# A change to a kernel

A Trainium2 kernel in raw Bass. Each change is traced through the code before it is run; then its result is given, and at the end why.

## The inputs

From the reference program:

~~~python
kernel_name = 'mk_adaln_d2_jaxref_r4_fc2bb1'
~~~

The reference program's inputs, by name, type and shape:

~~~text
L0_attn_x: float32 [4, 1024, 256]
L0_attn_wq_w: float32 [256, 256]
L0_attn_wq_b: float32 [256]
L0_attn_wk_w: float32 [256, 256]
L0_attn_wk_b: float32 [256]
L0_attn_wv_w: float32 [256, 256]
L0_attn_wv_b: float32 [256]
L0_attn_wo_w: float32 [256, 256]
L0_attn_wo_b: float32 [256]
L0_attn_qn_w: float32 [16]
L0_attn_kn_w: float32 [16]
L0_ffn_gate_v: float32 [8, 256]
L0_ffn_gate_g: float32 [8]
L0_ffn_gate_b: float32 [8]
L0_ffn_w1_v: float32 [8, 1024, 256]
L0_ffn_w1_g: float32 [8, 1024]
L0_ffn_b1: float32 [8, 1024]
L0_ffn_w2_v: float32 [8, 256, 1024]
L0_ffn_w2_g: float32 [8, 256]
L0_ffn_b2: float32 [8, 256]
L0_c: float32 [4, 256]
L0_wmod: float32 [256, 1536]
L1_attn_Wqkv: float32 [256, 768]
L1_attn_bqkv: float32 [768]
L1_attn_Wproj: float32 [256, 256]
L1_attn_bproj: float32 [256]
L1_ffn_ln_g: float32 [256]
L1_ffn_ln_b: float32 [256]
L1_ffn_rW: float32 [256, 8]
L1_ffn_rb: float32 [8]
L1_ffn_W1: float32 [8, 256, 512]
L1_ffn_b1: float32 [8, 512]
L1_ffn_W2: float32 [8, 512, 256]
L1_ffn_b2: float32 [8, 256]
L1_c: float32 [4, 256]
L1_wmod: float32 [256, 1536]
~~~

## The kernel

This version passes the check below. Parts that the changes do not touch are left out, as marked.

~~~python
from contextlib import ExitStack
import numpy as np
import concourse.bass as bass
from concourse import mybir
ACT = mybir.ActivationFunctionType
ALU = mybir.AluOpType
AX = mybir.AxisListType
F32 = mybir.dt.float32
BF16 = mybir.dt.bfloat16
F16 = mybir.dt.float16
U32 = mybir.dt.uint32
I32 = mybir.dt.int32
P = 128
B, L, D = 4, 1024, 256
N_TOK = B * L
TILES = N_TOK // P
TPB = L // P
DC = D // P
HEADS, HD = 16, 16
# ... lines 20 to 22 left out
EXPERTS = 8
ROWS = 256
XT = 2 * N_TOK // ROWS + EXPERTS
EPS = 1e-5
NEG = -1e30
SLOTS = 6
KROWS = SLOTS * HD
KAUG = KROWS + 3
QK = 4
HALF = 512
HT = HALF // P
def constants():
# ... lines 35 to 48 left out
    ang = (np.arange(L, dtype=np.float32)[None, :] * inv[(r % HD) // 2][:, None]).astype(np.float32)
# ... lines 50 to 52 left out
class Program:
# ... lines 54 to 56 left out
    def sb(self, ctx, name, shape, dt=F32):
        return ctx.enter_context(self.nc.sbuf_tensor(name, shape, dt))
    def ps(self, ctx, name, shape, dt=F32):
        return ctx.enter_context(self.nc.psum_tensor(name, shape, dt))
    def sem(self, ctx, name):
        handle = ctx.enter_context(self.nc.semaphore(name))
        ctx.callback(lambda: self.nc.gpsimd.sem_clear(handle))
        return handle
# ... lines 65 to 80 left out
    def resident(self, ctx):
        self.x = self.sb(ctx, "x_res", [P, TILES, D])
        self.ident = self.sb(ctx, "ident", [P, P])
# ... lines 84 to 87 left out
        self.mod_col = self.sb(ctx, "mod_col", [P, 2, 12, B])
# ... lines 89 to 91 left out
        self.mod_d = nc.dram_tensor("mod_d", (P, 2, 4, B, D), F32, kind="Internal").ap()
        self.parts_d = nc.dram_tensor("parts_d", (2, 3, QK * P, N_TOK), BF16, kind="Internal").ap()
        self.v_d = nc.dram_tensor("v_d", (2, N_TOK, 2 * D), F32, kind="Internal").ap()
    def setup(self):
        nc, d = self.nc, self.dram
        with ExitStack() as ctx:
            cT = self.sb(ctx, "cT", [P, 2, DC, B])
            sT = self.sb(ctx, "sT", [P, 2, DC, B])
            sgm = self.sb(ctx, "sgm", [P, 2, DC, B])
            sbc = self.sb(ctx, "sbc", [P, 2, DC, B, P])
# ... lines 102 to 104 left out
            mod_row = self.sb(ctx, "mod_row", [P, 2, 4, B, D])
# ... lines 106 to 121 left out
            with nc.Block() as block:
                @block.sync
                def _(sp):
# ... lines 125 to 129 left out
                    sp.dma_start(self.ident[:, :], d["c_ident"]).then_inc(const_in, 16)
# ... lines 131 to 138 left out
                def _(pool):
                    pool.memset(ones[:, :], 1.0).then_inc(ones_set, 1)
                    pool.wait_ge(const_in, 48)
                    pool.tensor_copy(self.ident_bf[:, :], self.ident[:, :]).then_inc(cast, 1)
                    pool.tensor_copy(self.ident_h[:, :], self.ident[:, :]).then_inc(cast, 1)
# ... lines 144 to 150 left out
                def _(dve):
                    dve.wait_ge(sig, 1)
                    nc.vector.tensor_tensor(sT[:, :, :, :], cT[:, :, :, :], sgm[:, :, :, :], ALU.mult).then_inc(silu, 1)
                    dve.wait_ge(silu, 1)
                    dve.wait_ge(ones_set, 1)
                    for l in range(2):
                        for c in range(DC):
                            for b in range(B):
                                nc.vector.tensor_scalar(sbc[:, l, c, b, :], ones[:, :], sT[:, l, c, b:b + 1], None, ALU.mult).then_inc(spread, 1)
                    for l in range(2):
                        dve.wait_ge(col_mm, l + 1)
                        cols = pcol[:, l, 0:12 * B].rearrange("p (m b) -> p m b", b=B)
                        nc.vector.tensor_copy(self.mod_col[:, l, :, :], cols).then_inc(mod_ch, 1)
                        dve.wait_ge(mod_ch, 2 * l + 1)
                        ca = self.mod_col[:, l, :, :].rearrange("p (g six) b -> p g six b", six=6)[:, :, 2:4, :]
                        nc.vector.tensor_scalar(ca, ca, 1.0, None, ALU.add).then_inc(mod_ch, 1)
                    n = 0
                    for l in range(2):
                        for kind in range(4):
                            for bp in range(B // 2):
# ... lines 171 to 173 left out
                                if kind >= 2:
                                    nc.vector.tensor_scalar(dst, src, float(kind - 2), None, ALU.add).then_inc(row_ev, 1)
                                else:
                                    dve.wait_ge(row_ev, n)
                                    m = 4 + 3 * (l * 4 + kind * 2 + bp)
                                    nc.vector.tensor_scalar(gtmp[:, :, :], src, 0.0, 2.0, ALU.is_ge, ALU.mult).then_inc(mod_ch, 1)
                                    dve.wait_ge(mod_ch, m + 1)
                                    nc.vector.tensor_scalar(gtmp[:, :, :], gtmp[:, :, :], -1.0, None, ALU.add).then_inc(mod_ch, 1)
                                    dve.wait_ge(mod_ch, m + 2)
                                    nc.vector.tensor_tensor(dst, gtmp[:, :, :], src, ALU.mult).then_inc(mod_ch, 1)
                                    dve.wait_ge(mod_ch, m + 3)
                                    nc.vector.scalar_tensor_tensor(out=dst, in0=dst, scalar=0.25, in1=gtmp[:, :, :], op0=ALU.max, op1=ALU.mult).then_inc(row_ev, 1)
                                n += 1
                @block.tensor
                def _(pe):
                    pe.wait_ge(silu, 1)
                    for l in range(2):
                        for m in range(12):
                            for c in range(DC):
                                mm = nc.tensor.matmul(pcol[:, l, m * B:(m + 1) * B], wmod[:, l, c, m * P:(m + 1) * P], sT[:, l, c, :],
                                                      start=(c == 0), stop=(c == DC - 1))
                        mm.then_inc(col_mm, 1)
                    pe.wait_ge(spread, 2 * DC * B)
                    n = 0
                    for l in range(2):
                        for kind, at in enumerate((2, 5, 3, 4)):
                            for bp in range(B // 2):
                                if n >= 4:
                                    pe.wait_ge(row_ev, n - 3)
                                for bb in range(2):
                                    for c in range(DC):
                                        mm = nc.tensor.matmul(prow[:, n % 4, bb * D:(bb + 1) * D], sbc[:, l, c, 2 * bp + bb, :],
                                                              wmod[:, l, c, at * D:(at + 1) * D], start=(c == 0), stop=(c == DC - 1))
                                mm.then_inc(row_mm, 1)
                                n += 1
    def project(self, layer):
        nc, d = self.nc, self.dram
        rope = layer == 1
        with ExitStack() as ctx:
# ... lines 213 to 253 stand in the diff
                    with nc.allow_non_contiguous_dma(reason="bias and norm columns"):
                        if rope:
                            sp.dma_start(w[:, :, :], d["L1_attn_Wqkv"].rearrange("(c p) n -> p c n", p=P)).then_inc(w_in, 16)
                            sp.dma_start(bias[:, :], d["L1_attn_bqkv"][0:2 * D].rearrange("(c p) -> p c", p=P)).then_inc(w_in, 16)
                            sp.dma_start(bv[:, :], d["L1_attn_bqkv"][2 * D:3 * D].partition_broadcast(P)).then_inc(w_in, 16)
                            sp.dma_start(cs[:, :, :], d["c_rope"]).then_inc(w_in, 16)
                            sp.dma_start(aux[:, :], d["c_swap"]).then_inc(w_in, 16)
                        else:
                            for j, n in enumerate("qkv"):
                                sp.dma_start(w[:, :, j * D:(j + 1) * D], d[f"L0_attn_w{n}_wT"].rearrange("(c p) n -> p c n", p=P)).then_inc(w_in, 16)
                            for j, n in enumerate("qk"):
                                sp.dma_start(bias[:, 2 * j:2 * j + 2], d[f"L0_attn_w{n}_b"].rearrange("(c p) -> p c", p=P)).then_inc(w_in, 16)
                            sp.dma_start(bv[:, :], d["L0_attn_wv_b"].partition_broadcast(P)).then_inc(w_in, 16)
# ... lines 267 to 414 stand in the diff
            if layer == 0:
                ks = list(range(max(0, i - 1), i + 1))
                for h0 in range(0, HG, 4 // len(ks)):
                    out.append((i, range(h0, h0 + 4 // len(ks)), ks, 0))
            else:
                n = i + 1
                per = 4 if n == 1 else 2 if n == 2 else 1
                for h0 in range(0, HG, per):
                    out.append((i, range(h0, h0 + per), list(range(0, min(n, 4))), 0))
                    if n > 4:
                        out.append((i, range(h0, h0 + per), list(range(4, n)), 1))
        return out
    def exp_units(self, layer):
        out = []
        for c in range(2):
            unit = []
            for j in range(TPB):
                lo, hi = j, (TPB if layer else j + 2)
                lo, hi = max(lo, 4 * c), min(hi, 4 * c + 4)
                if lo < hi:
                    unit.append((j, (lo - 4 * c) * P, (hi - 4 * c) * P))
            out.append(unit)
        return out
    def attend(self, layer):
        nc = self.nc
        with ExitStack() as ctx:
            T = f"a{layer}_"
            SETS = 4
            sb = lambda n, s, t=F32: self.sb(ctx, T + n, s, t)
            sem = lambda n: self.sem(ctx, T + n)
            Ks = [sb(f"Ks{i}", [KAUG, HG, L], BF16) for i in range(SETS)]
            Qs = [sb(f"Qs{i}", [KAUG, HG, L], BF16) for i in range(SETS)]
            V4 = [sb(f"V4{i}", [P, TPB, HG, 2 * HD]) for i in range(SETS)]
            NP = 4
            probs = sb("probs", [P, NP, 2, HALF])
            mx = sb("mx", [P, 2, HG, TPB])
            nm = sb("nm", [P, HG * TPB])
            nmr = sb("nmr", [HG * TPB, P])
            nmp = sb("nmp", [HG * TPB, 3, P], BF16)
            oT = sb("oT", [P, HALF])
# ... lines 455 to 475 left out
            def load(sp, par, b, hg):
                pd = self.parts_d[layer]
                row = lambda base: bass.ds(hg * (HG * HD) + base, HG * HD)
                for dst, base, slots in ((Qs[par], 0, SLOT_Q), (Ks[par], D, SLOT_K)):
                    for s, part in enumerate(slots):
                        src = pd[part, row(base), bass.ds(b * L, L)].rearrange("(g e) n -> e g n", e=HD)
                        sp.dma_start(dst[s * HD:(s + 1) * HD, :, :], src).then_inc(kq_in[par], 16)
                vsrc = self.v_d[layer][bass.ds(b * L, L), bass.ds(hg * (HG * 2 * HD), HG * 2 * HD)].rearrange("(t p) n -> p t n", p=P)
# ... lines 484 to 488 left out
            def pe_max(pe, par, s, u):
                i, hs, ks, part = maxu[u]
# ... lines 491 to 493 left out
                for n, h in enumerate(hs):
                    o = n * cols
                    diag = i in ks
                    mm = nc.tensor.matmul(pmx[:, u % 2, o:o + cols], Qs[par][0:KROWS, h, i * P:(i + 1) * P],
                                          Ks[par][0:KROWS, h, ks[0] * P:ks[0] * P + cols], start=True, stop=not diag, skip_group_check=True)
                    if diag and layer:
                        mm = nc.tensor.matmul(pmx[:, u % 2, o + cols - P:o + cols], self.ident_bf[:, :], mask[:, 0, :], start=False, stop=True, skip_group_check=True)
                    elif diag:
                        mm = nc.tensor.matmul(pmx[:, u % 2, o:o + cols], self.ident_bf[:, :], mask[:, 0, 2 * P - cols:2 * P], start=False, stop=True, skip_group_check=True)
                mm.then_inc(s_done, 1)
            def pe_nmT(pe, s):
                pe.wait_ge(nm_ready, s + 1)
                nc.tensor.transpose(pms[0:HG * TPB, 0:P], nm[:, :], self.ident[:, :]).then_inc(nmT_done, 1)
            def pe_st(pe, par, s, u):
# ... lines 508 to 510 left out
                for hh in range(2):
                    h = 2 * pr + hh
                    out = pst[:, 2 * (u % 2) + hh, :]
                    g0, g1 = c * HALF + q0, c * HALF + q1
                    diag = j * P - c * HALF if layer else q0
                    masked = (0 <= diag) if layer else True
                    mm = nc.tensor.matmul(out[:, q0:q1], Ks[par][:, h, j * P:(j + 1) * P], Qs[par][:, h, g0:g1], start=True, stop=not masked, skip_group_check=True)
                    if masked and layer:
                        mm = nc.tensor.matmul(out[:, diag:diag + P], self.ident_bf[:, :], mask[:, 1, :], start=False, stop=True, skip_group_check=True)
                    elif masked:
                        m0 = g0 - j * P
                        mm = nc.tensor.matmul(out[:, q0:q1], self.ident_bf[:, :], mask[:, 1, m0:m0 + q1 - q0], start=False, stop=True, skip_group_check=True)
                mm.then_inc(st_done, 1)
            def pe_pv(pe, par, s, v):
# ... lines 525 to 528 left out
                for h in range(HG):
                    mm = nc.tensor.matmul(pacc[32 * h:32 * h + 32, q0:q1], V4[par][:, j, h, :], probs[:, (2 * v + h // 2) % NP, h % 2, q0:q1],
                                          start=(k == 0), stop=(k == len(halves[c]) - 1), skip_group_check=True)
                mm.then_inc(pv_done, 1)
            def pe_oT(pe, s, c):
                pe.wait_ge(acc_out, 2 * s + c + 1)
                for t in range(4):
                    tr = nc.tensor.transpose(pms[:, t * P:(t + 1) * P], oT[:, t * P:(t + 1) * P], self.ident[:, :])
                tr.then_inc(oT_done, 1)
            seq = []
            for v in range(NV):
                seq += [("st", 2 * v), ("st", 2 * v + 1)]
                if v:
                    seq.append(("pv", v - 1))
                if v == len(halves[0]) + 1:
                    seq.append(("oT", 0))
            seq.append(("pv", NV - 1))
# ... lines 546 to 556 left out
            def pe_body(pe, par, s, maxes):
                for kind, a in plan:
                    if kind == "st":
                        pe_st(pe, par, s, a)
                    elif kind == "pv":
                        pe_pv(pe, par, s, a)
                    elif kind == "oT":
# ... lines 564 to 567 left out
                    elif maxes and kind == "max":
                        pe_max(pe, (par + 1) % SETS, s + 1, a)
                    elif maxes and kind == "nmT":
                        pe.wait_ge(norm_done, 2 * s + 2)
                        pe_nmT(pe, s + 1)
            def dve_max(dve, s, u):
                i, hs, ks, part = maxu[u]
# ... lines 575 to 577 left out
                nc.vector.tensor_reduce(mx[:, part, hs[0]:hs[0] + len(hs), i], src, AX.X, ALU.max).then_inc(m_done, 1)
# ... lines 579 to 678 left out
    def out_project(self, layer):
        nc, d = self.nc, self.dram
        with ExitStack() as ctx:
# ... lines 682 to 686 left out
            at = sb("at", [P, 2, D])
# ... lines 688 to 690 left out
            ptr = self.ps(ctx, T + "ptr", [P, 2, 512])
            py = self.ps(ctx, T + "py", [P, 2, 512])
            w_in, copied, tr_done, aT_ready, y_done, y_ch, x_done = (sem(n) for n in ("w_in", "copied", "tr_done", "aT_ready", "y_done", "y_ch", "x_done"))
            wname, bname = ("L0_attn_wo_wT", "L0_attn_wo_b") if layer == 0 else ("L1_attn_Wproj", "L1_attn_bproj")
            with nc.Block() as block:
# ... lines 696 to 709 left out
                def _(pe):
                    pe.wait_ge(w_in, 48)
                    with pe.Fori(0, TILES // 2) as r:
                        for par in range(2):
                            t = 2 * r + par
                            pe.wait_ge(copied, t + 1)
                            for c in range(DC):
                                tr = nc.tensor.transpose(ptr[:, par, c * P:(c + 1) * P], at[:, par, c * P:(c + 1) * P], self.ident[:, :])
# ... lines 718 to 720 left out
                            for c in range(DC):
                                mm = nc.tensor.matmul(py[:, par, 0:D], aT[:, par, c, :], wo[:, c, :], start=(c == 0), stop=(c == DC - 1))
                            mm.then_inc(y_done, 1)
                @block.vector
                def _(dve):
                    dve.wait_ge(w_in, 48)
                    dve.sem_inc(x_done, 2)
                    with dve.Fori(0, B) as b:
                        with dve.Fori(0, TPB // 2) as r:
                            for par in range(2):
# ... lines 731 to 737 left out
                                xt = self.x[:, bass.ds(t, 1), :].rearrange("p a d -> p (a d)")
                                nc.vector.tensor_tensor(xt, xt, y[:, par, :], ALU.add).then_inc(x_done, 1)
    def moe(self, layer):
        nc = self.nc
        with ExitStack() as ctx:
# ... lines 743 to 746 left out
            NH = self.NH
# ... lines 748 to 754 left out
            self.slot = self.sb(ctx, T + "slot", [P, 2, TILES], U32)
# ... lines 756 to 768 left out
    def moe_weights(self, layer):
# ... lines 770 to 773 left out
        with ExitStack() as ctx:
# ... lines 775 to 778 left out
            sq = sb("sq", [P, 2048])
# ... lines 780 to 789 left out
            sq1, ss1, sq2, ss2, root, w2_scaled, hi1, lo1, hi2, lo2, ch, gsq, gss, groot, zeroed = (
# ... lines 791 to 793 left out
            with nc.Block() as block:
# ... lines 795 to 845 left out
                def _(pe):
# ... lines 847 to 850 left out
                    for c in range(DC):
                        mm = nc.tensor.matmul(pgs[:, 0:EXPERTS], ones[:, :], sq[:, c * EXPERTS:(c + 1) * EXPERTS], start=(c == 0), stop=(c == DC - 1))
# ... lines 853 to 910 left out
            stats = sb("stats", [P, HT, nc.vector.BN_STATS_DIM])
            mv = sb("mv", [P, HT, 2])
            sd = sb("sd", [P, HT])
            rstd = sb("rstd", [P, HT])
            eps = sb("eps", [P, 1])
# ... lines 916 to 919 left out
            ptr = self.ps(ctx, T + "ptr", [P, 2, 512])
# ... lines 921 to 923 left out
            stats_seen = sem("stats_seen")
# ... lines 925 to 1034 left out
            at = sb("at", [P, TILES])
# ... lines 1036 to 1146 left out
    def moe_tiles(self, layer):
# ... lines 1148 to 1150 left out
        with ExitStack() as ctx:
# ... lines 1152 to 1161 left out
            py = self.ps(ctx, T + "py", [P, 2, 512])
# ... lines 1163 to 1166 left out
            G = NH // 2
# ... lines 1168 to 1343 left out
~~~

## The check

Each version is built for the chip and then run in the instruction-level simulator with its race detector on. The run must end, and the outputs must be finite and agree with the reference within bounds. A version can fail by a data race, a semaphore race, a deadlock, NaN or inf, wrong values, a read of memory that it has not written, or a refusal by the build. The simulator fills memory that was never written with NaN and refuses most reads of bytes that still belong to an earlier tile. The race detector takes semaphore waits and drains, with what follows from them, as order. Queue order serves between TensorE's matmuls and transposes, except in the row-tile case below; on another engine it does not order a compute instruction's write after an earlier compute instruction's read, whatever the distance. It also counts as data races, when nothing orders them, two engines on one PSUM bank and 32-partition quadrant, reads included; two matmuls from different row tiles of one tiling mode into one bank and quadrant; and two Pool instructions in which different Q7 cores both read or both write the same 16 partitions, the cores being counted from each operand's start partition. A wait on an engine's compute instruction covers its earlier compute instructions. Most reads of SBUF or PSUM bytes last written under another tensor's name are refused, padding included.

## Change 1, to the kernel above

~~~diff
--- before.py
+++ after.py
@@ -213,41 +213,65 @@
             T = f"p{layer}_"
             sb = lambda n, s, t=F32: self.sb(ctx, T + n, s, t)
             sem = lambda n: self.sem(ctx, T + n)
+            HEADS_CH = P // HD
             w = sb("w", [P, DC, 3 * D])
             bias = sb("bias", [P, QK])
             nw = sb("nw", [P, 2])
             bv = sb("bv", [P, D])
             aux = sb("aux", [P, P])
             cs = sb("cs", [P, 2, L]) if rope else None
-            stats = sb("stats", [P, HT, nc.vector.BN_STATS_DIM])
-            mv = sb("mv", [P, HT, 2])
-            sd = sb("sd", [P, HT])
-            rstd = sb("rstd", [P, HT])
+            stats = sb("stats", [P, 2, nc.vector.BN_STATS_DIM])
+            mv = sb("mv", [P, 4, 2])
+            sd = sb("sd", [P, 4])
+            rstd = sb("rstd", [P, 4])
             eps = sb("eps", [P, 1])
             modb = sb("modb", [P, 2, DC])
-            xn = sb("xn", [P, 2, HT, D])
+            xn = sb("xn", [P, 4, D])
             hT = sb("hT", [P, 2, DC, HALF])
-            u = sb("u", [P, 2, HALF])
-            sq = sb("sq", [P, 2, HALF])
-            rn = sb("rn", [P, 2, HALF])
-            un = sb("un", [P, 2, HALF])
+            raw = sb("raw", [P, 2, HALF]) if not rope else None
+            u = sb("u", [P, 4, HALF])
+            side = sb("side", [P, 2, HALF])
+            rn = sb("rn", [P, 2, HALF]) if rope else sb("rn", [P, 2, HT * HEADS_CH])
+            wide = sb("wide", [P, HALF]) if not rope else None
+            un = sb("un", [P, 4, HALF])
             rem = sb("rem", [P, 2, HALF])
-            part = sb("part", [P, 2, QK, 3, HALF], BF16)
+            part = sb("part", [P, 4, 3, HALF], BF16)
             vt = sb("vt", [P, 2, HT, HEADS, 2 * HD])
             ptr = self.ps(ctx, T + "ptr", [P, 2, 512])
             pqk = self.ps(ctx, T + "pqk", [P, 2, 512])
             pax = self.ps(ctx, T + "pax", [P, 2, 512])
             pv = self.ps(ctx, T + "pv", [P, 2, 512])
-            w_in, vt_set, sd_ready, rstd_ready, rn_ready = (sem(n) for n in ("w_in", "vt_set", "sd_ready", "rstd_ready", "rn_ready"))
-            ln, modc = sem("ln"), sem("modc")
-            xn_ready, tr_done, h_ready, qk_done, v_done = (sem(n) for n in ("xn_ready", "tr_done", "h_ready", "qk_done", "v_done"))
-            u_ready, sq_ready, aux_done, post, un_ready = (sem(n) for n in ("u_ready", "sq_ready", "aux_done", "post", "un_ready"))
-            hi_ready, rem_ready, mid_ready, lo_ready, v_ready = (sem(n) for n in ("hi_ready", "rem_ready", "mid_ready", "lo_ready", "v_ready"))
-            part_out = [sem("part_out0"), sem("part_out1")]
+            w_in, vt_set = sem("w_in"), sem("vt_set")
+            stats_ready, stats_seen, mv_ready, sd_ready, rstd_ready = (sem(n) for n in ("stats_ready", "stats_seen", "mv_ready", "sd_ready", "rstd_ready"))
+            xn_ready, tr_done, mod_ready, h_ready, qk_done, v_done, v_ready = (sem(n) for n in ("xn_ready", "tr_done", "mod_ready", "h_ready", "qk_done", "v_done", "v_ready"))
+            raw_ready, u_ready, side_ready, aux_done, mean_ready, rn_ready = (sem(n) for n in ("raw_ready", "u_ready", "side_ready", "aux_done", "mean_ready", "rn_ready"))
+            rms_ready, wide_ready, spread_done = sem("rms_ready"), sem("wide_ready"), sem("spread_done")
+            un_ready, hi_ready, rem_ready, mid_ready, lo_ready = (sem(n) for n in ("un_ready", "hi_ready", "rem_ready", "mid_ready", "lo_ready"))
+            part_out = [sem(f"part_out{i}") for i in range(4)]
             v_out = [sem("v_out0"), sem("v_out1")]
-            stats_seen = sem("stats_seen")
-            weights = 16 * (9 if not rope else 5)
-            POST = 2 if rope else 3
+            constants_in = 16 * (9 if not rope else 5)
+            UNITS = 2 * QK
+            AHEAD = 6
+            HIGH = 3 if rope else 5
+            LAST = HIGH + 2
+            def unit(b, k, behind):
+                q = k - behind
+                if q < 0:
+                    b, q = b - 1, q + UNITS
+                elif q >= UNITS:
+                    b, q = b + 1, q - UNITS
+                if isinstance(b, int) and not 0 <= b < B:
+                    return None
+                return b, q
+            def run(eng, slot):
+                for k in range(-AHEAD, UNITS):
+                    slot(0, k)
+                with eng.Fori(1, B - 1) as b:
+                    for k in range(UNITS):
+                        slot(b, k)
+                for k in range(UNITS + LAST + 1):
+                    slot(B - 1, k)
+            used = lambda count: not isinstance(count, int) or count > 0
             with nc.Block() as block:
                 @block.sync
                 def _(sp):
@@ -267,148 +291,230 @@
                             sp.dma_start(nw[:, 0:1], d["qn_rep"].rearrange("(p a) -> p a", a=1)).then_inc(w_in, 16)
                             sp.dma_start(nw[:, 1:2], d["kn_rep"].rearrange("(p a) -> p a", a=1)).then_inc(w_in, 16)
                             sp.dma_start(aux[:, :], d["c_heads"]).then_inc(w_in, 16)
-                    for half in range(2):
-                        sp.sem_inc(v_out[half], 16)
-                        sp.sem_inc(part_out[half], 16)
                     pd = self.parts_d[layer].rearrange("s (c p) n -> p c s n", p=P)
                     vd = self.v_d[layer].rearrange("(t p) n -> p t n", p=P)
                     with sp.Fori(0, B) as b:
-                        for half in range(2):
-                            n = 2 * b + half
-                            sp.wait_ge(v_ready, HT * n + HT)
-                            sp.dma_start(vd[:, bass.ds(n * HT, HT), :], vt[:, half, :, :, :].rearrange("p t h e -> p t (h e)")).then_inc(v_out[half], 16)
-                            sp.wait_ge(lo_ready, QK * n + QK)
-                            for ch in range(QK):
-                                sp.dma_start(pd[:, ch, :, bass.ds(n * HALF, HALF)], part[:, half, ch, :, :]).then_inc(part_out[half], 16)
+                        for q in range(UNITS):
+                            n, half = UNITS * b + q, q // QK
+                            sp.wait_ge(lo_ready, n + 1)
+                            sp.dma_start(pd[:, q % QK, :, bass.ds((2 * b + half) * HALF, HALF)], part[:, q % 4, :, :]).then_inc(part_out[q % 4], 16)
+                            if q % QK == QK - 1:
+                                sp.wait_ge(v_ready, n + 1)
+                                sp.dma_start(vd[:, bass.ds((2 * b + half) * HT, HT), :], vt[:, half, :, :, :].rearrange("p t h e -> p t (h e)")).then_inc(v_out[half], 16)
                     for half in range(2):
-                        sp.wait_ge(v_out[half], 16 * B + 16)
-                        sp.wait_ge(part_out[half], 16 * QK * B + 16)
+                        sp.wait_ge(v_out[half], 16 * B)
+                    for i in range(4):
+                        sp.wait_ge(part_out[i], 16 * 2 * B)
                 @block.gpsimd
                 def _(pool):
                     pool.memset(vt[:, :, :, :, HD + 1:2 * HD], 0.0).then_inc(vt_set, 1)
                     pool.memset(vt[:, :, :, :, HD:HD + 1], 1.0).then_inc(vt_set, 1)
                     pool.memset(eps[:, :], EPS).then_inc(vt_set, 1)
+                    pool.wait_ge(w_in, constants_in)
+                    def slot(b, k):
+                        if not rope and (at := unit(b, k, 1)):
+                            n, q = UNITS * at[0] + at[1], at[1]
+                            pool.wait_ge(u_ready, n + 1)
+                            if used(n - 1):
+                                pool.wait_ge(aux_done, n - 1)
+                            nc.gpsimd.tensor_tensor(side[:, q % 2, :], u[:, q % 4, :], u[:, q % 4, :], ALU.mult).then_inc(side_ready, 1)
+                        if rope and (at := unit(b, k, 1)):
+                            n, q = UNITS * at[0] + at[1], at[1]
+                            half = q // QK
+                            pool.wait_ge(u_ready, n + 1)
+                            if used(n - 1):
+                                pool.wait_ge(un_ready, n - 1)
+                            nc.gpsimd.tensor_tensor(side[:, q % 2, :], u[:, q % 4, :], cs[:, 0, half * HALF:(half + 1) * HALF], ALU.mult).then_inc(side_ready, 1)
+                        if at := unit(b, k, LAST):
+                            n, q = UNITS * at[0] + at[1], at[1]
+                            pool.wait_ge(mid_ready, n + 1)
+                            nc.gpsimd.tensor_tensor(part[:, q % 4, 2, :], rem[:, q % 2, :], part[:, q % 4, 1, :], ALU.subtract).then_inc(lo_ready, 1)
+                    run(pool, slot)
                 @block.vector
                 def _(dve):
-                    dve.wait_ge(w_in, weights)
+                    dve.wait_ge(w_in, constants_in)
                     dve.wait_ge(vt_set, 2)
-                    with dve.Fori(0, B) as b:
-                        for half in range(2):
-                            n = 2 * b + half
-                            xt = lambda t: self.x[:, bass.ds(TPB * b + HT * half + t, 1), :].rearrange("p a d -> p (a d)")
-                            K = 2 * HT
-                            for t in range(HT):
-                                nc.vector.bn_stats(stats[:, t, :], xt(t)).then_inc(ln, 1)
-                            dve.wait_ge(ln, K * n + HT)
+                    def slot(b, k):
+                        norm = unit(b, k, -AHEAD)
+                        if norm:
+                            n, q = UNITS * norm[0] + norm[1], norm[1]
+                            nc.vector.bn_stats(stats[:, q % 2, :], self.x[:, bass.ds(n, 1), :].rearrange("p a d -> p (a d)")).then_inc(stats_ready, 1)
+                        if at := unit(b, k, 1):
+                            n, q = UNITS * at[0] + at[1], at[1]
+                            half, t = q // QK, q % QK
+                            dve.wait_ge(v_done, n + 1)
+                            if t == 0 and used(at[0]):
+                                dve.wait_ge(v_out[half], 16 * at[0])
+                            nc.vector.tensor_tensor(vt[:, half, t, :, 0:HD], pv[:, q % 2, 0:D].rearrange("p (h e) -> p h e", e=HD),
+                                                    bv[:, :].rearrange("p (h e) -> p h e", e=HD), ALU.add).then_inc(v_ready, 1)
+                            if not rope:
+                                dve.wait_ge(raw_ready, n + 1)
+                                if used(n - 3):
+                                    dve.wait_ge(un_ready, n - 3)
+                                nc.vector.tensor_scalar(u[:, q % 4, :], raw[:, q % 2, :], 1e4, -1e4, ALU.min, ALU.max).then_inc(u_ready, 1)
+                        if norm:
+                            n, q = UNITS * norm[0] + norm[1], norm[1]
+                            dve.wait_ge(stats_ready, n + 1)
                             dve.sem_inc(stats_seen, 1)
-                            for t in range(HT):
-                                nc.vector.bn_aggr(mv[:, t, :], stats[:, t, :]).then_inc(ln, 1)
-                            dve.wait_ge(ln, K * n + 2 * HT)
+                            nc.vector.bn_aggr(mv[:, q % 4, :], stats[:, q % 2, :]).then_inc(mv_ready, 1)
+                        if not rope and (at := unit(b, k, 5)):
+                            n, q = UNITS * at[0] + at[1], at[1]
+                            ch = q % QK
+                            dve.wait_ge(spread_done, n + 1)
+                            if used(n - 3):
+                                dve.wait_ge(rem_ready, n - 3)
+                            nc.vector.scalar_tensor_tensor(out=un[:, q % 4, :], in0=u[:, q % 4, :], scalar=nw[:, ch // 2:ch // 2 + 1], in1=pax[:, 1, :],
+                                                           op0=ALU.mult, op1=ALU.mult).then_inc(un_ready, 1)
+                        if at := unit(b, k, HIGH + 1):
+                            n, q = UNITS * at[0] + at[1], at[1]
+                            dve.wait_ge(hi_ready, n + 1)
+                            if used(n - 1):
+                                dve.wait_ge(lo_ready, n - 1)
+                            nc.vector.tensor_tensor(rem[:, q % 2, :], un[:, q % 4, :], part[:, q % 4, 0, :], ALU.subtract).then_inc(rem_ready, 1)
+                        if at := unit(b, k, 2):
+                            n, q = UNITS * at[0] + at[1], at[1]
+                            half = q // QK
+                            dve.wait_ge(aux_done, n + 1)
+                            if not rope:
+                                nc.vector.tensor_scalar(rn[:, q % 2, :], pax[:, 0, 0:HT * HEADS_CH], 1.0 / HD, EPS, ALU.mult, ALU.max).then_inc(mean_ready, 1)
+                            else:
+                                nc.vector.tensor_tensor(rn[:, q % 2, :], pax[:, q % 2, :], cs[:, 1, half * HALF:(half + 1) * HALF], ALU.mult).then_inc(mean_ready, 1)
+                        if not rope and (at := unit(b, k, 3)):
+                            n, q = UNITS * at[0] + at[1], at[1]
+                            dve.wait_ge(rms_ready, n + 1)
+                            nc.vector.reciprocal(rn[:, q % 2, :], rn[:, q % 2, :]).then_inc(rn_ready, 1)
+                        if at := unit(b, k, 1 - AHEAD):
+                            n, q = UNITS * at[0] + at[1], at[1]
                             dve.wait_ge(sd_ready, n + 1)
-                            nc.vector.reciprocal(rstd[:, :], sd[:, :]).then_inc(rstd_ready, 1)
+                            nc.vector.reciprocal(rstd[:, q % 4:q % 4 + 1], sd[:, q % 4:q % 4 + 1]).then_inc(rstd_ready, 1)
+                        if rope and (at := unit(b, k, 2)):
+                            n, q = UNITS * at[0] + at[1], at[1]
+                            dve.wait_ge(side_ready, n + 1)
+                            dve.wait_ge(mean_ready, n + 1)
+                            if used(n - 3):
+                                dve.wait_ge(rem_ready, n - 3)
+                            nc.vector.tensor_tensor(un[:, q % 4, :], side[:, q % 2, :], rn[:, q % 2, :], ALU.add).then_inc(un_ready, 1)
+                        if at := unit(b, k, 1 - AHEAD):
+                            n, q = UNITS * at[0] + at[1], at[1]
                             dve.wait_ge(rstd_ready, n + 1)
-                            for t in range(HT):
-                                nc.vector.tensor_scalar(xn[:, half, t, :], xt(t), mv[:, t, 0:1], rstd[:, t:t + 1], ALU.subtract, ALU.mult).then_inc(xn_ready, 1)
-                            for t in range(HT):
-                                dve.wait_ge(v_done, HT * n + t + 1)
-                                if t == 0:
-                                    dve.wait_ge(v_out[half], 16 * b + 16)
-                                nc.vector.tensor_tensor(vt[:, half, t, :, 0:HD], pv[:, t % 2, 0:D].rearrange("p (h e) -> p h e", e=HD),
-                                                        bv[:, :].rearrange("p (h e) -> p h e", e=HD), ALU.add).then_inc(v_ready, 1)
-                                m = QK * n + t
-                                ch, g = t, t % 2
-                                if not rope:
-                                    dve.wait_ge(qk_done, m + 1)
-                                    nc.vector.tensor_scalar(un[:, g, :], pqk[:, g, :], bias[:, ch:ch + 1], 1e4, ALU.add, ALU.min).then_inc(post, 1)
-                                    dve.wait_ge(post, POST * m + 1)
-                                    nc.vector.tensor_scalar(u[:, g, :], un[:, g, :], -1e4, None, ALU.max).then_inc(u_ready, 1)
-                                    dve.wait_ge(aux_done, m + 1)
-                                    nc.vector.tensor_scalar(rn[:, g, :], pax[:, g, :], 1.0 / HD, EPS, ALU.mult, ALU.max).then_inc(post, 1)
-                                    dve.wait_ge(rn_ready, m + 1)
-                                    nc.vector.reciprocal(rn[:, g, :], rn[:, g, :]).then_inc(post, 1)
-                                    dve.wait_ge(post, POST * m + 3)
-                                    nc.vector.scalar_tensor_tensor(out=un[:, g, :], in0=u[:, g, :], scalar=nw[:, ch // 2:ch // 2 + 1], in1=rn[:, g, :],
-                                                                   op0=ALU.mult, op1=ALU.mult).then_inc(un_ready, 1)
-                                else:
-                                    dve.wait_ge(u_ready, m + 1)
-                                    nc.vector.tensor_tensor(sq[:, g, :], u[:, g, :], cs[:, 0, half * HALF:(half + 1) * HALF], ALU.mult).then_inc(post, 1)
-                                    dve.wait_ge(aux_done, m + 1)
-                                    nc.vector.tensor_tensor(rn[:, g, :], pax[:, g, :], cs[:, 1, half * HALF:(half + 1) * HALF], ALU.mult).then_inc(post, 1)
-                                    dve.wait_ge(post, POST * m + 2)
-                                    nc.vector.tensor_tensor(un[:, g, :], sq[:, g, :], rn[:, g, :], ALU.add).then_inc(un_ready, 1)
-                                dve.wait_ge(hi_ready, m + 1)
-                                nc.vector.tensor_tensor(rem[:, g, :], un[:, g, :], part[:, half, ch, 0, :], ALU.subtract).then_inc(rem_ready, 1)
-                                dve.wait_ge(mid_ready, m + 1)
-                                nc.vector.tensor_tensor(part[:, half, ch, 2, :], rem[:, g, :], part[:, half, ch, 1, :], ALU.subtract).then_inc(lo_ready, 1)
+                            if used(n - 3):
+                                dve.wait_ge(tr_done, n - 3)
+                            nc.vector.tensor_scalar(xn[:, q % 4, :], self.x[:, bass.ds(n, 1), :].rearrange("p a d -> p (a d)"), mv[:, q % 4, 0:1], rstd[:, q % 4:q % 4 + 1],
+                                                    ALU.subtract, ALU.mult).then_inc(xn_ready, 1)
+                    run(dve, slot)
                 @block.scalar
                 def _(act):
-                    act.wait_ge(w_in, weights)
+                    act.wait_ge(w_in, constants_in)
                     act.wait_ge(vt_set, 3)
-                    with act.Fori(0, B) as b:
-                        for half in range(2):
-                            n = 2 * b + half
-                            if half == 0:
+                    def slot(b, k):
+                        if not rope and (at := unit(b, k, 4)):
+                            n, q = UNITS * at[0] + at[1], at[1]
+                            act.wait_ge(rn_ready, n + 1)
+                            if used(n):
+                                act.wait_ge(spread_done, n)
+                            nc.scalar.activation(wide[:, :].rearrange("p (g e) -> p g e", e=HD), rn[:, q % 2, :].unsqueeze(2).broadcast_to([P, HT * HEADS_CH, HD]),
+                                                 ACT.Copy).then_inc(wide_ready, 1)
+                        if not rope and (at := unit(b, k, 3)):
+                            n, q = UNITS * at[0] + at[1], at[1]
+                            act.wait_ge(mean_ready, n + 1)
+                            nc.scalar.activation(rn[:, q % 2, :], rn[:, q % 2, :], ACT.Sqrt, bias=eps[:, :]).then_inc(rms_ready, 1)
+                        if at := unit(b, k, 1 - AHEAD):
+                            n, q = UNITS * at[0] + at[1], at[1]
+                            act.wait_ge(mv_ready, n + 1)
+                            nc.scalar.activation(sd[:, q % 4:q % 4 + 1], mv[:, q % 4, 1:2], ACT.Sqrt, bias=eps[:, :]).then_inc(sd_ready, 1)
+                        if at := unit(b, k, 2 - AHEAD):
+                            n, q = UNITS * at[0] + at[1], at[1]
+                            half, t = q // HT, q % HT
+                            if q == 0:
+                                if used(n):
+                                    act.wait_ge(h_ready, n)
                                 for j in range(2):
-                                    nc.scalar.activation(modb[:, j, :], self.mod_col[:, layer, 2 * j:2 * j + 2, bass.ds(b, 1)].rearrange("p c a -> p (c a)"),
-                                                         ACT.Copy).then_inc(modc, 1)
-                                act.wait_ge(modc, 2 * b + 2)
-                            act.wait_ge(ln, 2 * HT * n + 2 * HT)
-                            nc.scalar.activation(sd[:, :], mv[:, :, 1], ACT.Sqrt, bias=eps[:, :]).then_inc(sd_ready, 1)
-                            for t in range(HT):
-                                act.wait_ge(tr_done, HT * n + t + 1)
-                                for c in range(DC):
-                                    a = nc.scalar.activation(hT[:, half, c, t * P:(t + 1) * P], ptr[:, t % 2, c * P:(c + 1) * P], ACT.Identity,
-                                                             bias=modb[:, 0, c:c + 1], scale=modb[:, 1, c:c + 1])
-                                a.then_inc(h_ready, 1)
-                            for ch in range(QK):
-                                m, g = QK * n + ch, ch % 2
-                                if not rope:
-                                    act.wait_ge(u_ready, m + 1)
-                                    nc.scalar.activation(sq[:, g, :], u[:, g, :], ACT.Square).then_inc(sq_ready, 1)
-                                    act.wait_ge(post, POST * m + 2)
-                                    nc.scalar.activation(rn[:, g, :], rn[:, g, :], ACT.Sqrt, bias=eps[:, :]).then_inc(rn_ready, 1)
-                                else:
-                                    act.wait_ge(qk_done, m + 1)
-                                    nc.scalar.activation(u[:, g, :], pqk[:, g, :], ACT.Identity, bias=bias[:, ch:ch + 1]).then_inc(u_ready, 1)
-                                act.wait_ge(un_ready, m + 1)
-                                if ch == 0:
-                                    act.wait_ge(part_out[half], 16 * QK * b + 16)
-                                nc.scalar.activation(part[:, half, ch, 0, :], un[:, g, :], ACT.Copy).then_inc(hi_ready, 1)
-                                act.wait_ge(rem_ready, m + 1)
-                                nc.scalar.activation(part[:, half, ch, 1, :], rem[:, g, :], ACT.Copy).then_inc(mid_ready, 1)
+                                    nc.scalar.activation(modb[:, j, :], self.mod_col[:, layer, 2 * j:2 * j + 2, bass.ds(at[0], 1)].rearrange("p c a -> p (c a)"),
+                                                         ACT.Copy).then_inc(mod_ready, 1)
+                                act.wait_ge(mod_ready, 2 * at[0] + 2)
+                            act.wait_ge(tr_done, n + 1)
+                            for c in range(DC):
+                                a = nc.scalar.activation(hT[:, half, c, t * P:(t + 1) * P], ptr[:, q % 2, c * P:(c + 1) * P], ACT.Identity,
+                                                         bias=modb[:, 0, c:c + 1], scale=modb[:, 1, c:c + 1])
+                            a.then_inc(h_ready, 1)
+                        if at := unit(b, k, 0):
+                            n, q = UNITS * at[0] + at[1], at[1]
+                            ch = q % QK
+                            act.wait_ge(qk_done, n + 1)
+                            if not rope:
+                                if used(n - 1):
+                                    act.wait_ge(u_ready, n - 1)
+                                nc.scalar.activation(raw[:, q % 2, :], pqk[:, q % 2, :], ACT.Identity, bias=bias[:, ch:ch + 1]).then_inc(raw_ready, 1)
+                            else:
+                                if used(n - 3):
+                                    act.wait_ge(un_ready, n - 3)
+                                nc.scalar.activation(u[:, q % 4, :], pqk[:, q % 2, :], ACT.Identity, bias=bias[:, ch:ch + 1]).then_inc(u_ready, 1)
+                        if at := unit(b, k, HIGH):
+                            n, q = UNITS * at[0] + at[1], at[1]
+                            act.wait_ge(un_ready, n + 1)
+                            left = 2 * at[0] + q // 4
+                            if used(left):
+                                act.wait_ge(part_out[q % 4], 16 * left)
+                            nc.scalar.activation(part[:, q % 4, 0, :], un[:, q % 4, :], ACT.Copy).then_inc(hi_ready, 1)
+                        if at := unit(b, k, HIGH + 1):
+                            n, q = UNITS * at[0] + at[1], at[1]
+                            act.wait_ge(rem_ready, n + 1)
+                            nc.scalar.activation(part[:, q % 4, 1, :], rem[:, q % 2, :], ACT.Copy).then_inc(mid_ready, 1)
+                    run(act, slot)
                 @block.tensor
                 def _(pe):
-                    pe.wait_ge(w_in, weights)
-                    with pe.Fori(0, B) as b:
-                        for half in range(2):
-                            n = 2 * b + half
+                    pe.wait_ge(w_in, constants_in)
+                    def slot(b, k):
+                        if at := unit(b, k, 2 - AHEAD):
+                            n, q = UNITS * at[0] + at[1], at[1]
+                            pe.wait_ge(xn_ready, n + 1)
+                            if used(n - 1):
+                                pe.wait_ge(h_ready, n - 1)
+                            for c in range(DC):
+                                tr = nc.tensor.transpose(ptr[:, q % 2, c * P:(c + 1) * P], xn[:, q % 4, c * P:(c + 1) * P], self.ident[:, :])
+                            tr.then_inc(tr_done, 1)
+                        if rope and (at := unit(b, k, 1)):
+                            n, q = UNITS * at[0] + at[1], at[1]
+                            pe.wait_ge(u_ready, n + 1)
+                            if used(n - 1):
+                                pe.wait_ge(mean_ready, n - 1)
+                            nc.tensor.matmul(pax[:, q % 2, :], aux[:, :], u[:, q % 4, :], start=True, stop=True).then_inc(aux_done, 1)
+                        if not rope and (at := unit(b, k, 2)):
+                            n, q = UNITS * at[0] + at[1], at[1]
+                            pe.wait_ge(side_ready, n + 1)
+                            if used(n):
+                                pe.wait_ge(mean_ready, n)
                             for t in range(HT):
-                                pe.wait_ge(xn_ready, HT * n + t + 1)
-                                if t >= 2:
-                                    pe.wait_ge(h_ready, HT * n + t - 1)
-                                for c in range(DC):
-                                    tr = nc.tensor.transpose(ptr[:, t % 2, c * P:(c + 1) * P], xn[:, half, t, c * P:(c + 1) * P], self.ident[:, :])
-                                tr.then_inc(tr_done, 1)
-                            pe.wait_ge(h_ready, HT * n + HT)
+                                mm = nc.tensor.matmul(pax[:, 0, t * HEADS_CH:(t + 1) * HEADS_CH], side[:, q % 2, t * P:(t + 1) * P],
+                                                      aux[:, :].rearrange("p (h e) -> p h e", e=HD)[:, :, 0], start=True, stop=True)
+                            mm.then_inc(aux_done, 1)
+                        if at := unit(b, k, 0):
+                            n, q = UNITS * at[0] + at[1], at[1]
+                            half, ch = q // QK, q % QK
+                            if ch == 0:
+                                pe.wait_ge(h_ready, n + HT)
+                            if used(n - 1):
+                                if rope:
+                                    pe.wait_ge(u_ready, n - 1)
+                                else:
+                                    pe.wait_ge(raw_ready, n - 1)
+                            for c in range(DC):
+                                mm = nc.tensor.matmul(pqk[:, q % 2, :], w[:, c, ch * P:(ch + 1) * P], hT[:, half, c, :], start=(c == 0), stop=(c == DC - 1))
+                            mm.then_inc(qk_done, 1)
+                            if used(n - 1):
+                                pe.wait_ge(v_ready, n - 1)
+                            for c in range(DC):
+                                mm = nc.tensor.matmul(pv[:, q % 2, 0:D], hT[:, half, c, ch * P:(ch + 1) * P], w[:, c, 2 * D:3 * D], start=(c == 0), stop=(c == DC - 1))
+                            mm.then_inc(v_done, 1)
+                        if not rope and (at := unit(b, k, 4)):
+                            n, q = UNITS * at[0] + at[1], at[1]
+                            pe.wait_ge(wide_ready, n + 1)
+                            if used(n):
+                                pe.wait_ge(un_ready, n)
                             for t in range(HT):
-                                ch, g = t, t % 2
-                                m = QK * n + ch
-                                if t >= 2:
-                                    pe.wait_ge(un_ready, m - 1)
-                                for c in range(DC):
-                                    mm = nc.tensor.matmul(pqk[:, g, :], w[:, c, ch * P:(ch + 1) * P], hT[:, half, c, :], start=(c == 0), stop=(c == DC - 1))
-                                mm.then_inc(qk_done, 1)
-                                if t >= 2:
-                                    pe.wait_ge(v_ready, HT * n + t - 1)
-                                for c in range(DC):
-                                    mm = nc.tensor.matmul(pv[:, t % 2, 0:D], hT[:, half, c, t * P:(t + 1) * P], w[:, c, 2 * D:3 * D], start=(c == 0), stop=(c == DC - 1))
-                                mm.then_inc(v_done, 1)
-                                if not rope:
-                                    pe.wait_ge(sq_ready, m + 1)
-                                    nc.tensor.matmul(pax[:, g, :], aux[:, :], sq[:, g, :], start=True, stop=True).then_inc(aux_done, 1)
-                                else:
-                                    pe.wait_ge(u_ready, m + 1)
-                                    nc.tensor.matmul(pax[:, g, :], aux[:, :], u[:, g, :], start=True, stop=True).then_inc(aux_done, 1)
+                                mm = nc.tensor.matmul(pax[:, 1, t * P:(t + 1) * P], wide[:, t * P:(t + 1) * P], self.ident[:, :], start=True, stop=True)
+                            mm.then_inc(spread_done, 1)
+                    run(pe, slot)
     def max_units(self, layer):
         out = []
         for i in range(TPB):
~~~

### Trace

1. The hunks, in order.
 - Allocation hunk: `stats` goes to 2 slots, and `mv`, `sd`, `rstd`, `xn`, `u`, `un` and `part` to 4. Layer 0 gains `raw` (2) and `wide` (1), `side` replaces `sq`, and layer-0 `rn` becomes `[P, 2, 32]`. PSUM stays at `ptr`, `pqk`, `pax` and `pv`, two banks each.
 - Semaphores: per-unit counters, four `part_out`, and `run`/`unit`, a software pipeline with `UNITS = 8` and `AHEAD = 6`. `HIGH` is 5 in layer 0 and 3 in layer 1.
 - Sync hunk: one store of `part` per unit, one of `vt` per half, no pre-increments.
 - Pool hunk: it computes `side` and the low part.
 - Vector, Scalar and Tensor hunks: every stage moves into `slot(b, k)` at its own distance behind.

2. Space and PSUM. Four PSUM tensors of `[P, 2, 512]` fp32 take 2 banks each, 8 in all, as before. `part` shrinks from 2·4·3·512·2 = 24576 bytes to 4·3·512·2 = 12288. `u` and `un` each grow from 4096 to 8192 and `xn` shrinks from 8192 to 4096. Layer 0 adds `raw` 4096 and `wide` 2048, while its `rn` drops from 4096 to 256. The sum falls, so space is no concern.

3. Operand legality. Pool reads `u`, `cs`, `rem` and `part`, all in SBUF. The layer-0 Pool product is `side = u*u`. The matmul `pax[:, 0, t*8:(t+1)*8]` uses 128x128 `side` as the stationary operand and 8 columns of `aux` as the moving one, so it gives per-token head sums. The spread multiplies `wide[:, t*P:(t+1)*P]` by `self.ident`, which transposes it back to feature-by-token. The shapes agree: 4·8 = 32 columns in `rn`, and 32·16 = 512 in `wide`.

4. The driver. `run` calls slots -6..7 with b = 0, loops b = 1..2 over slots 0..7, and ends with b = 3 and k up to 15 in layer 0. In the prologue `unit(0, k, behind)` returns None when k - behind is below 0. At k = 8 with b = 3, a lookahead gives b = 4 and is dropped. Each unit 0..31 is therefore visited once per stage.

5. LayerNorm lead. Slot -6 does statistics of unit 0. Slot -5 does the standard deviation and `xn` of unit 0, and slot -4 the transpose and `hT`. At slot 0 the projection waits `h_ready` >= 4, supplied by units 0..3 in slots -4..-1. `stats[q%2]` is rewritten after the previous slot's `stats_ready` wait, whose own increment comes from a `bn_stats` later than the old aggregation. That closes the slot reuse.

6. PSUM reuse in `ptr`, `pqk` and `pv`. Unit n waits for count n-1, so unit n-2 of the same bank has been read. Bank `pax[:, 0]` waits `mean_ready` >= n, and bank `pax[:, 1]` waits `un_ready` >= n. Each holds the single previous reader.

7. `hT` half reuse. Unit 8 writes half 0 at slot 4, and Scalar first waits `tr_done` >= 9. That transpose follows slot 3's matmuls on the Tensor queue, which are the last readers of half 0. It is ordered.

8. Question: does the four-slot `u` ring of layer 0 have room for its lifetime? Vector writes `u` at distance 1:
 `if used(n - 3): dve.wait_ge(un_ready, n - 3)`
 The reader that releases a slot is also on Vector, at distance 5: `if not rope and (at := unit(b, k, 5))`, which ends in `.then_inc(un_ready, 1)`. It is the only incrementer of `un_ready` in layer 0.

9. Early slots by hand on Vector, layer 0.
 - k = 1: u(0), n-3 = -3, no wait.
 - k = 4: u(3), n-3 = 0, `used(0)` is false, no wait. The `un` stage gives `unit(0, 4, 5)` = None.
 - k = 5: u(4), n-3 = 1, so the wait is `un_ready` >= 1. The stage for un(0) is in this same slot, printed after the `u` stage and after `bn_aggr`.
 `un_ready` is still 0, and its first increment stands behind the wait on the same queue. Vector cannot reach it.

10. Could another engine raise it? Scalar and Tensor only wait on `un_ready`; Pool increments it in neither layer. There is no initial `sem_inc` on it. The tensors and semaphores are named per layer, so no count arrives from elsewhere. In general, at slot k the wait wants k-4 while only k-5 have been issued, so the shortfall is structural. Vector stops at slot 5, `rn_ready` and `xn_ready` stop, and every other engine stalls in turn.

11. Layer 1 for contrast. `u` is written by Scalar at distance 0 with `un_ready` >= n-3 = k-3, so un(k-4) is wanted. Vector produces it at distance 2, in slot k-2. Nothing is circular there.

12. Layer-0 `rn` reuse. Vector's mean(k-2) writes `rn[:, q % 2, :]`, and Scalar's wide(k-4) reads the same slot, both in slot k. At k = 4 that is mean(2) against wide(0). Before mean(2), Vector has waited `raw_ready` >= 4 (Scalar slot 3) and `aux_done` >= 3. Tensor's aux(2) waited `side_ready` >= 3 and `mean_ready` >= 2. None of these covers wide(0), which is Scalar's first instruction of slot 4, and `rms_ready` of that slot is waited on only after the mean. This write after read looks unordered, a second fault.

13. Layer-1 `rn`: mean(k-2) against un(k-4). Slot k waits `hi_ready` for unit k-4 before it, and Scalar's high copy waited `un_ready` >= k-3. Closed.

14. Store side. `part[q%4]` is rewritten after `part_out[q%4]` >= 16·(2b + q//4), the count of earlier stores from that slot, with one store outstanding per slot semaphore. The final waits of 16·8 and 16·4 match 8 stores per `part` slot and 4 per `vt` half.

15. Weighing. The self-wait of steps 8 to 10 holds on every schedule: Vector waits for an increment that only its own later instruction makes. The `rn` overlap of step 12 is a real second candidate and lies one slot earlier, but its report depends on following several indirect orders, while the stall needs none. The forecast is that layer 0's projection hangs at Vector slot 5, with a data race as the alternative report.

Verdict before the run: it deadlocks (chance of passing: 2 in 100).

### Result

The version failed with a data race.

~~~text
RaceCondition: Single-core race (core 0)
WRITE(p0_rn) without proper synchronization with prior op READ(p0_rn) which is Activation instruction #34, but this WRITE is only synchronized with Activation instructions through #33.
Prior Instruction I-1393 : ACT Activation wait:S[p0_rn_ready]>=1 out=[dt.float32@p0_wide_set:[[512, 128], [1, 512]]] in=[dt.float32@p0_rn_set:[[64, 128], [1, 32], [0, 16]], 0, 1, 0] func=ActivationFunctionType.Copy  update:S[p0_wide_ready]++1
Current Instruction I-743 : DVE TensorScalarPtr wait:S[p0_aux_done]>=3 out=[dt.float32@p0_rn_set:[[64, 128], [1, 32]]] in=[dt.float32@p0_pax_set:[[1024, 128], [1, 32]], 0.0625, 0.00001] op0=AluOpType.mult reverse0=False op1=AluOpType.max reverse1=False apply_transpose=False is_tensor_scalar_addr=False is_scalar_tensor_tensor=False is_tensor_tensor_scan=False negate_second_output=False  update:S[p0_mean_ready]++1
~~~

## Trying a fix

Step 12 found it: I-743 is mean(2), `p0_aux_done` >= 3, overwriting the `p0_rn` slot that I-1393, wide(0), Activation #34, reads; its waits reach #33. The mean needs `wide_ready` >= n - 1. Steps 8 to 10's self-wait stands next, so `u` must follow `un`.

~~~diff
--- before.py
+++ after.py
@@ -348,9 +348,4 @@
                             nc.vector.tensor_tensor(vt[:, half, t, :, 0:HD], pv[:, q % 2, 0:D].rearrange("p (h e) -> p h e", e=HD),
                                                     bv[:, :].rearrange("p (h e) -> p h e", e=HD), ALU.add).then_inc(v_ready, 1)
-                            if not rope:
-                                dve.wait_ge(raw_ready, n + 1)
-                                if used(n - 3):
-                                    dve.wait_ge(un_ready, n - 3)
-                                nc.vector.tensor_scalar(u[:, q % 4, :], raw[:, q % 2, :], 1e4, -1e4, ALU.min, ALU.max).then_inc(u_ready, 1)
                         if norm:
                             n, q = UNITS * norm[0] + norm[1], norm[1]
@@ -366,4 +361,10 @@
                             nc.vector.scalar_tensor_tensor(out=un[:, q % 4, :], in0=u[:, q % 4, :], scalar=nw[:, ch // 2:ch // 2 + 1], in1=pax[:, 1, :],
                                                            op0=ALU.mult, op1=ALU.mult).then_inc(un_ready, 1)
+                        if not rope and (at := unit(b, k, 1)):
+                            n, q = UNITS * at[0] + at[1], at[1]
+                            dve.wait_ge(raw_ready, n + 1)
+                            if used(n - 3):
+                                dve.wait_ge(un_ready, n - 3)
+                            nc.vector.tensor_scalar(u[:, q % 4, :], raw[:, q % 2, :], 1e4, -1e4, ALU.min, ALU.max).then_inc(u_ready, 1)
                         if at := unit(b, k, HIGH + 1):
                             n, q = UNITS * at[0] + at[1], at[1]
@@ -377,4 +378,6 @@
                             dve.wait_ge(aux_done, n + 1)
                             if not rope:
+                                if used(n - 1):
+                                    dve.wait_ge(wide_ready, n - 1)
                                 nc.vector.tensor_scalar(rn[:, q % 2, :], pax[:, 0, 0:HT * HEADS_CH], 1.0 / HD, EPS, ALU.mult, ALU.max).then_inc(mean_ready, 1)
                             else:
~~~

In slot k the mean waits for wide(k-4), the first Scalar instruction of that slot, which needs only `rn_ready` and `spread_done` from slot k-1, so no cycle forms. Placed after `un`, the write of u(k-1) waits for un(k-5), already issued. Tensor's spread(k-4) needs that same `un` and nothing later on Vector. Space and final counts stay. The remaining risk is a wrong value or an order missed elsewhere in the rewritten pipeline, which tracing did not show. Chance of passing: 86 in 100.

The patched version deadlocked.

~~~text
DeadlockException: Deadlock detected!
simulate(): machine quiescent with 22 timeline(s) still parked — deadlock:
  Core 0: SP waits for PL, PL waits for DVE, DVE waits for SP.
  The program has branches, so an instruction said to be still to come may never run.
  Core 0: SP is stuck at I-19952 (FusedRegOps, just before kernel.py:300): p0_lo_ready (Sem147) is 2 and must be >= 3. PL I-510 (TensorTensor, kernel.py:331) adds 1 on each pass of its loop, and PL is stuck in that loop at I-517; 22 more instructions would add to it.
  Core 0: PL is stuck at I-517 (RegisterAlu, just before kernel.py:320): p0_u_ready (Sem135) is 8 and must be >= 9. DVE I-855 (TensorScalarPtr, kernel.py:368) adds 1 on each pass of its loop, and DVE is stuck in that loop at I-902; 16 more instructions would add to it.
[cut]
~~~

### A second try, on top of the first

The race is gone and the printed part names no wait on `un_ready`; a third fault, which the first try missed, now shows. SP waits for `p0_lo_ready` >= 3, the Pool for `p0_u_ready` >= 9, which is u(8), and the Vector engine for SP; the rest is cut. In Vector slot 9, v(8) has t == 0 and at[0] == 1, so it waits for `v_out[0]` >= 16. The change puts that store behind the `part` store of unit 3, which needs low(3) of Pool slot 10. The Pool stands in slot 9 at side(8), whose u(8) follows v(8). `vt` itself is full at v(3), in slot 4. The store can therefore go ahead of its half's first `part` store, waiting for `v_ready` >= n + QK; moving u(8) again would leave later `lo_ready` and `hi_ready` waits short.

~~~diff
--- before.py
+++ after.py
@@ -297,9 +297,9 @@
                         for q in range(UNITS):
                             n, half = UNITS * b + q, q // QK
+                            if q % QK == 0:
+                                sp.wait_ge(v_ready, n + QK)
+                                sp.dma_start(vd[:, bass.ds((2 * b + half) * HT, HT), :], vt[:, half, :, :, :].rearrange("p t h e -> p t (h e)")).then_inc(v_out[half], 16)
                             sp.wait_ge(lo_ready, n + 1)
                             sp.dma_start(pd[:, q % QK, :, bass.ds((2 * b + half) * HALF, HALF)], part[:, q % 4, :, :]).then_inc(part_out[q % 4], 16)
-                            if q % QK == QK - 1:
-                                sp.wait_ge(v_ready, n + 1)
-                                sp.dma_start(vd[:, bass.ds((2 * b + half) * HT, HT), :], vt[:, half, :, :, :].rearrange("p t h e -> p t (h e)")).then_inc(v_out[half], 16)
                     for half in range(2):
                         sp.wait_ge(v_out[half], 16 * B)
~~~

For a half that starts at unit n, the `vt` store needs v(n+3) of Vector slot n+4 and, ahead of it on SP, low(n-1) of Pool slot n+6 in layer 0 or n+4 in layer 1. The next writer waits in slot n+9, so both come first. The `part` store still waits for low(n), later than v(n+3) in both layers, so its ring gains no cycle. Store counts and final waits are unchanged. An order or value fault hidden later remains possible. Chance of passing: 88 in 100.

The patched version passed the check.

The pass confirms the three edits together in the simulator; none was tested alone, and the patched version was not run on a chip. The patch cures the faults. It gives up the freedom of each layer-0 mean to pass `wide` of two units before. In the second cause, "`lo_ready` and `hi_ready` waits short" is wrong of `hi_ready`: high(3) is in slot 8, and low(3) lacks rem(3), which stands behind v(8).

## Why change 1 failed

The check's rule decides: a write after another engine's read needs a chain of waits. Before the change Scalar read `rn` only for the root, which Vector awaited through `rn_ready`; the last reader was Vector itself. The change added Scalar's `wide` as a later reader, and no wait of Vector's before the mean of two units later covers it: the `spread_done` wait of that slot reaches only the unit before.

The second run adds a rule: what raises a count must not need work that stands behind the wait for it.

A chip may be harmed: the Trainium skill's architecture overview says that engines run in parallel and that unsynchronised access to the same memory is a real hazard.

The trace in hindsight. Step 12 found the exact pair and the missing wait. Step 15 went wrong, ranking first the stall at "Vector slot 5" although the race lies in slot 4, which runs before it. "Its report depends on following several indirect orders" was no reason: step 12 had already followed them, and the slot numbers decided it.

The stall of steps 8 to 10 holds by the code, though no run showed it, since both patched versions put the `u` stage behind `un`.

Step 14 checked the counts of the stores but not when Sync reaches them, and so missed another cycle in layer 0, which the first try's run showed. In the failing version the first `vt` store stood behind `lo_ready` >= 4. Vector at slot 9 waits for that store, while `rem` of unit 3, which that count needs, stands later in the same slot.

To carry over. When a loop becomes a software pipeline, compare each ring's depth with the distance from its write to its last cross-engine read, and name the wait that covers that read. Do the same for each store: find the slot in which its queue can reach it. If several faults are found on one engine's queue, rank them by the slot in which that engine first reaches each.
